# A change to a kernel

A Trainium2 kernel in raw Bass. Each change is traced through the code before it is run; then its result is given, and at the end why.

## The inputs

The reference program's inputs, by name, type and shape:

~~~text
L0_attn_x: float32 [4, 512, 128]
L0_attn_Wq: float32 [128, 128]
L0_attn_Wk: float32 [8, 128]
L0_attn_Wv: float32 [8, 128]
L0_attn_Wf: float32 [128, 128]
L0_attn_bf: float32 [128]
L0_ffn_gate_kernel: float32 [128, 16]
L0_ffn_gate_bias: float32 [16]
L0_ffn_w_gate: float32 [16, 128, 64]
L0_ffn_w_up: float32 [16, 128, 64]
L0_ffn_w_down: float32 [16, 64, 128]
L0_ffn_sw_gate: float32 [128, 128]
L0_ffn_sw_up: float32 [128, 128]
L0_ffn_sw_down: float32 [128, 128]
~~~

## The kernel

This version passes the check below. Parts that the changes do not touch are left out, as marked.

~~~python
from contextlib import ExitStack
import concourse.bass as bass
from concourse import mybir
ALU = mybir.AluOpType
ACT = mybir.ActivationFunctionType
AX = mybir.AxisListType
F32 = mybir.dt.float32
F32R = mybir.dt.float32r
P = 128
NB, SEQ, D = 4, 512, 128
NT = SEQ // P
E, M = 16, 64
CH = E * M // P + 1
NP2 = CH - 1
GROUPS, TOP_GROUPS, TOP_K, ROUTE_SCALE = 4, 2, 4, 2.5
HD, WINDOW = 8, 32
NH = D // HD
EPS = 1e-5
BR = P // 2 + 1
UNITS = 2 * NB
PICKED = -1e30
MASKED = -2.0 ** 100
G4 = 4
NG = NB * G4
B32, B64 = SEQ // 32, SEQ // 64
W32, W64 = 96, 128
PAD = 32
KROW = SEQ + 2 * PAD
PARTS = 3 * HD
KQ = 98
HID_LAG, DOWN_LAG = 3, 5
RING, CRING = 8, 8
PASS = NB * CH
SLOTS = PASS + DOWN_LAG
FFN1, ATTN, FFN2 = 0, 1, 2
def timeline():
    order = [(FFN1, s) for s in range(PASS)]
    late = [(FFN1, s) for s in range(PASS, SLOTS)]
    for t in range(NG + 3):
        order.append((ATTN, t))
        order += late[2 * t:2 * t + 2]
    order += [(FFN2, 0), (ATTN, NG + 3)]
    order += [(FFN2, s) for s in range(1, SLOTS)]
    return order
TIMELINE = timeline()
X_STATS = {(FFN1, 0): 1, (FFN1, 7): 2, (FFN1, 16): 3, (ATTN, 9): 4, (ATTN, 14): 5, (FFN2, 7): 6, (FFN2, 16): 7}
X_NORM = {(FFN1, 2): 1, (FFN1, 9): 2, (FFN1, 18): 3, (ATTN, 11): 4, (ATTN, 16): 5, (FFN2, 9): 6, (FFN2, 18): 7}
X_COLUMNS = {(FFN1, 3): 1, (FFN1, 10): 2, (FFN1, 19): 3, (ATTN, 12): 4, (FFN2, 1): 5, (FFN2, 10): 6, (FFN2, 19): 7}
LOGITS = {(FFN1, 4): 1, (FFN1, 11): 2, (FFN1, 20): 3, (ATTN, 13): 4, (FFN2, 2): 5, (FFN2, 11): 6, (FFN2, 20): 7}
ROUTE_STEPS = 21
ROUTE = {(FFN1, 0): (0, 0, 6), (FFN1, 1): (0, 6, 12), (FFN1, 2): (0, 12, 17), (FFN1, 3): (0, 17, 21),
         (FFN1, 5): (1, 0, 6), (FFN1, 6): (1, 6, 12), (FFN1, 7): (1, 12, 17), (FFN1, 8): (1, 17, 21),
         (ATTN, 14): (4, 0, 7), (ATTN, 15): (4, 7, 14), (ATTN, 16): (4, 14, 21)}
for _kind, _first in ((FFN1, 2), (FFN2, 5)):
    for _r in range(_first, _first + 2 + (_kind == FFN2)):
        _s = 3 + CH * (_r - _first) + (CH if _kind == FFN1 else 0)
        for _i, (_a, _b) in enumerate(((0, 4), (4, 8), (8, 12), (12, 16), (16, 21))):
            ROUTE[(_kind, _s + _i)] = (_r, _a, _b)
COMB = {(FFN1, 4): 0, (FFN1, 9): 1, (FFN1, 17): 2, (FFN1, 26): 3, (ATTN, 17): 4, (FFN2, 8): 5, (FFN2, 17): 6,
        (FFN2, 26): 7}
Y_COPY = {(FFN1, 15): 0, (FFN1, 24): 1, (FFN1, 33): 2, (ATTN, 3): 3, (FFN2, 15): 4, (FFN2, 24): 5, (FFN2, 33): 6}
Y_ROWS = {(FFN1, 16): 0, (FFN1, 25): 1, (FFN1, 34): 2, (ATTN, 3): 3, (FFN2, 16): 4, (FFN2, 25): 5, (FFN2, 34): 6}
XA_STATS = {(FFN1, 19): 0, (FFN1, 30): 1, (ATTN, 1): 2, (ATTN, 5): 3}
XA_NORM = {(FFN1, 20): 0, (FFN1, 31): 1, (ATTN, 2): 2, (ATTN, 6): 3}
XA_COLUMNS = {(FFN1, 22): 0, (ATTN, 0): 1, (ATTN, 4): 2, (ATTN, 8): 3}
Q_PROJ = {(FFN1, 24): 0, (ATTN, 1): 1, (ATTN, 5): 2, (ATTN, 9): 3}
KV_PROJ = {(FFN1, 25): 0, (ATTN, 1): 1, (ATTN, 5): 2, (ATTN, 9): 3}
V_ROWS = {(FFN1, 27): 0, (ATTN, 2): 1, (ATTN, 6): 2, (ATTN, 10): 3}
Q_SPREAD = {(FFN1, 32): (0, 0), (FFN1, 34): (0, 1), (ATTN, 3): (1, 0), (ATTN, 4): (1, 1), (ATTN, 7): (2, 0),
            (ATTN, 8): (2, 1), (ATTN, 11): (3, 0), (ATTN, 12): (3, 1)}
PROJECT = {(ATTN, 7): 0, (ATTN, 11): 1, (ATTN, 15): 2, (ATTN, 19): 3}
def hids(n):
    return sum(1 for m in range(n + 1) if m % CH < NP2)
FIRST_DELAY = (3, 2, 2, 1, 1)
def chunks(kind, s, lag):
    if kind == ATTN:
        return []
    first = PASS if kind == FFN2 else 0
    def slot(n):
        return n - first + lag + (FIRST_DELAY[n] if lag and n < len(FIRST_DELAY) else 0)
    return [n for n in range(first, first + PASS) if slot(n) == s]
def windows(row, start, count, step, width):
    return bass.AP(tensor=row.tensor, offset=row.offset + start, ap=[list(row.ap[0]), [step, count], [1, width]])
def macaron(nc, x, wg, wu, wd, gk, gbias, wq, wkv, wf, bias_in, ones_in, ident_in, tri_in, mask32_in, qrows_in,
            krows_in, out):
    ctx = ExitStack()
    with ctx:
        def sb(name, shape, dt=F32):
            return ctx.enter_context(nc.sbuf_tensor(name, shape, dt))
        def ps(name, shape):
            return ctx.enter_context(nc.psum_tensor(name, shape, F32))
        def sem(name):
            return ctx.enter_context(nc.semaphore(name))
        X = sb("X", [P, NB, NT, D])
# ... lines 95 to 101 left out
        wkv_hi, wkv_lo = sb("wkv_hi", [P, P], F32R), sb("wkv_lo", [P, P], F32R)
        wf_sb = sb("wf_sb", [P, 2, D])
        bias_raw, bias_parts = sb("bias_raw", [BR, D]), sb("bias_parts", [BR, D], F32R)
        ones_raw, ones_rows = sb("ones_raw", [BR, P]), sb("ones_rows", [BR, P], F32R)
        ident = sb("ident", [P, P])
        tri = sb("tri", [P, GROUPS, GROUPS])
        half, eps, minus = sb("half", [P, NT]), sb("eps", [P, NT]), sb("minus", [P, NT])
        zeros = sb("zeros", [2 * PARTS, 2 * PAD])
        stats, mv = sb("stats", [P, NT, 6]), sb("mv", [P, NT, 2])
        var_eps, rstd = sb("var_eps", [P, NT]), sb("rstd", [P, NT])
        minus_mean, shift = sb("minus_mean", [P, NT]), sb("shift", [P, NT])
        xn = sb("xn", [P, NT, D])
        xt_hi, xt_lo = sb("xt_hi", [P, 2, SEQ], F32R), sb("xt_lo", [P, 2, SEQ], F32R)
        r_exp, r_logit_lo, r_logit = sb("r_exp", [P, NT, E]), sb("r_logit_lo", [P, NT, E]), sb("r_logit", [P, NT, E])
        r_den, r_score, r_choice = sb("r_den", [P, NT, E]), sb("r_score", [P, NT, E]), sb("r_choice", [P, NT, E])
        r_pair = sb("r_pair", [P, NT * GROUPS, 6])
        r_group = sb("r_group", [P, NT, GROUPS])
# ... lines 119 to 128 left out
        c_all = sb("c_all", [P, CRING, SEQ])
        ring = sb("ring", [P, RING, SEQ])
        y_sb = sb("y_sb", [P, SEQ])
        astats, amv = sb("astats", [P, NT, 6]), sb("amv", [P, NT, 2])
        avar_eps, arstd = sb("avar_eps", [P, NT]), sb("arstd", [P, NT])
# ... lines 134 to 155 left out
        pG, pU = ps("pG", [P, 2, SEQ]), ps("pU", [P, 2, SEQ])
        pY = ps("pY", [P, 2, SEQ])
        p0, p1 = ps("p0", [P, SEQ]), ps("p1", [P, SEQ])
        comb_dram = nc.dram_tensor("comb_dram", (2, E, SEQ), F32, kind="Internal").ap()
        q_dram = nc.dram_tensor("q_dram", (2, NH, PARTS, SEQ), F32, kind="Internal").ap()
        k_dram = nc.dram_tensor("k_dram", (2, PARTS, KROW), F32, kind="Internal").ap()
        mask32_dram = nc.dram_tensor("mask32_dram", (32, 3, W32), F32, kind="Internal").ap()
        qrows_dram = nc.dram_tensor("qrows_dram", (KQ - 2 - PARTS, 64), F32, kind="Internal").ap()
        krows_dram = nc.dram_tensor("krows_dram", (KQ - PARTS, 3, W64), F32, kind="Internal").ap()
        eye32_dram = nc.dram_tensor("eye32_dram", (32, 32), F32, kind="Internal").ap()
        x_in = [sem(f"x_in{b}") for b in range(NB)]
        wg_in, wu_in, wd_in = ([sem(f"{w}_in{i}") for i in range(3)] for w in ("wg", "wu", "wd"))
        ident_in_done, gk_in, route_in, attn_w_in, out_done = (
            sem(n) for n in ("ident_in_done", "gk_in", "route_in", "attn_w_in", "out_done"))
        rows_moved, rows_in, pads_in = sem("rows_moved"), sem("rows_in"), sem("pads_in")
        zeroed, diag_zeroed, pads_zeroed, v_zeroed = (
            sem(n) for n in ("zeroed", "diag_zeroed", "pads_zeroed", "v_zeroed"))
        gk_hi_done, gk_lo_done = sem("gk_hi_done"), sem("gk_lo_done")
        w_hi_done, w_lo_dve, w_lo_pool = sem("w_hi_done"), sem("w_lo_dve"), sem("w_lo_pool")
        wq_scaled_done, attn_hi_done, attn_lo_done = sem("wq_scaled_done"), sem("attn_hi_done"), sem("attn_lo_done")
        bias_hi_done, bias_lo_done = sem("bias_hi_done"), sem("bias_lo_done")
        stats_done, mv_done, eps_done, rstd_done, minus_done, shift_done, xn_done = (
            sem(n) for n in ("stats_done", "mv_done", "eps_done", "rstd_done", "minus_done", "shift_done", "xn_done"))
        xt_psum, xt_hi_done, xt_lo_done = sem("xt_psum"), sem("xt_hi_done"), sem("xt_lo_done")
        logits_psum, logits_lo_done, logits_done = sem("logits_psum"), sem("logits_lo_done"), sem("logits_done")
        gate_exp_done, route_step = sem("gate_exp_done"), sem("route_step")
        comb_psum, comb_t_done, comb_stored = sem("comb_psum"), sem("comb_t_done"), sem("comb_stored")
        c_in = [sem(f"c_in{e}") for e in range(CRING)]
        g_psum, u_psum, silu_done, gu_done = sem("g_psum"), sem("u_psum"), sem("silu_done"), sem("gu_done")
        hid_done, down_done = sem("hid_done"), sem("down_done")
        y_copied, y_back, x_added = sem("y_copied"), sem("y_back"), sem("x_added")
        astats_done, amv_done, aeps_done, arstd_done, acentred_done, axn_done = (
            sem(n) for n in ("astats_done", "amv_done", "aeps_done", "arstd_done", "acentred_done", "axn_done"))
        xa_psum, xa_hi_done, xa_lo_done = sem("xa_psum"), sem("xa_hi_done"), sem("xa_lo_done")
        q_psum, q_hi_done, q_lo_done = sem("q_psum"), sem("q_hi_done"), sem("q_lo_done")
# ... lines 191 to 204 left out
        def wait(eng, s, n):
            if n > 0:
                eng.wait_ge(s, n)
        def third(w, i):
            return w[:, i * 3 * P:(i + 1) * 3 * P]
        block = ctx.enter_context(nc.Block())
        @block.sync
        def _(sp):
# ... lines 213 to 226 left out
            def combine_weights(r):
                sp.wait_ge(comb_t_done, r + 1)
                sp.dma_start(comb_dram[r % 2], comb_t[:]).then_inc(comb_stored, 16)
                sp.wait_ge(comb_stored, 16 * (r + 1))
                for e in range(NP2):
                    if r > 0:
                        sp.wait_ge(hid_done, hids(CH * (r - 1) + e))
                    sp.dma_start(c_all[:, e], comb_dram[r % 2, 2 * e:2 * e + 2].unsqueeze(0)
                                 .to_broadcast([M, 2, SEQ])).then_inc(c_in[e], 16)
            def store_q(a):
                dst = q_dram[a % 2]
                if a >= 2:
                    for g in (G4 * a - 6, G4 * a - 5):
                        sp.wait_ge(q_t_in[g % 2], 16 * (g // 2 + 1))
                sp.wait_ge(q_hi_done, a + 1)
                sp.dma_start(dst[:, 0:HD], q_hi[:].bitcast(F32)).then_inc(q_stored, 16)
                sp.dma_start(dst[:, HD:2 * HD], q_hi[:].bitcast(F32)).then_inc(q_stored, 16)
                sp.wait_ge(q_lo_done, a + 1)
                sp.dma_start(dst[:, 2 * HD:3 * HD], q_lo[:].bitcast(F32)).then_inc(q_stored, 16)
            def store_k(a):
                dst = k_dram[a % 2, :, PAD:PAD + SEQ]
                if a >= 2:
                    sp.wait_ge(k_t_in[G4 - 1], 16 * (a - 1))
                sp.wait_ge(k_hi_done, a + 1)
                sp.dma_start(dst[0:HD], k_hi[:].bitcast(F32)).then_inc(k_stored, 16)
                sp.dma_start(dst[2 * HD:3 * HD], k_hi[:].bitcast(F32)).then_inc(k_stored, 16)
                sp.wait_ge(k_lo_done, a + 1)
                sp.dma_start(dst[HD:2 * HD], k_lo[:].bitcast(F32)).then_inc(k_stored, 16)
            def load_k_diag(a, h):
                sp.wait_ge(k_stored, 48 * (a + 1))
                if a > 0:
                    sp.wait_ge(s_psum, 2 * (G4 * (a - 1) + 2 * h + 2))
                for j in range(4):
                    sp.dma_start(k_diag[PARTS * j:PARTS * (j + 1), h, :, j, :].bitcast(F32),
                                 windows(k_dram[a % 2], 32 * h * B32 // 2, B32 // 2, 32, W32))\
                        .then_inc(k_diag_in[h], 16)
            def load_q_stage(a):
                sp.wait_ge(q_stored, 48 * (a + 1))
                wait(sp, q_rep_done, 2 * a)
                rows = q_dram[a % 2].rearrange("(c j) r t -> j r c t", j=4)
                for j in range(4):
                    sp.dma_start(q_stage[PARTS * j:PARTS * (j + 1)].bitcast(F32), rows[j]).then_inc(q_stage_in, 16)
            def load_q_t(n):
                a, g = divmod(n, G4)
                sp.wait_ge(q_stored, 48 * (a + 1))
                if n > 1:
                    sp.wait_ge(st_psum, 4 * (n - 1))
                sp.dma_start(q_t[0:PARTS, n % 2].bitcast(F32), q_dram[a % 2].rearrange("h r t -> r h t")
                             [:, :, P * g:P * (g + 1)]).then_inc(q_t_in[n % 2], 16)
            def load_k_t(a, g):
                sp.wait_ge(k_stored, 48 * (a + 1))
                if a > 0:
                    sp.wait_ge(st_psum, 4 * (G4 * (a - 1) + g + 1))
                sp.dma_start(k_t[0:PARTS, 2 * g:2 * g + 2].bitcast(F32),
                             windows(k_dram[a % 2], P * g, 2, 64, W64)).then_inc(k_t_in[g], 16)
            def store_out(b):
                sp.wait_ge(x_added, NB + b + 1)
                sp.dma_start(out_t[b], X[:, b]).then_inc(out_done, 16)
# ... lines 285 to 297 left out
            sp.wait_ge(rows_moved, 4 * 16)
            sp.wait_ge(pads_zeroed, 1)
            k_all = k_dram.rearrange("u r t -> (u r) t")
            sp.dma_start(windows(k_all, 0, 2, PAD + SEQ, PAD), zeros[:].rearrange("p (s k) -> p s k", s=2))\
# ... lines 302 to 308 left out
            combine_weights(2)
            sp.wait_ge(diag_zeroed, 1)
            sp.dma_start(q_rep[4 * PARTS:P].bitcast(F32).rearrange("p h b c q -> p (h b c) q"),
                         eye32_dram.unsqueeze(1).to_broadcast([32, 4 * B32, 32])).then_inc(rows_in, 16)
# ... lines 313 to 363 left out
                tiles = slice(h * NT // 2, (h + 1) * NT // 2)
                sp.dma_start(out_t[NB - 1][:, tiles], X[:, NB - 1, tiles]).then_inc(out_done, 16)
            sp.wait_ge(out_done, 16 * (NB + 1))
        @block.gpsimd
        def _(pool):
            pool.memset(half[:], -0.5).then_inc(zeroed, 1)
            pool.memset(eps[:], EPS).then_inc(zeroed, 1)
            pool.memset(minus[:], -1.0).then_inc(zeroed, 1)
            pool.memset(r_masked[:], PICKED).then_inc(zeroed, 1)
            pool.memset(comb[:], 0.0).then_inc(zeroed, 1)
            def rstd_of(r):
                pool.wait_ge(mv_done, NT * (r + 1))
                pool.tensor_tensor(var_eps[:], mv[:, :, 1], eps[:], ALU.add).then_inc(eps_done, 1)
                wait(pool, xn_done, NT * r)
                pool.tensor_tensor(minus_mean[:], mv[:, :, 0], minus[:], ALU.mult).then_inc(minus_done, 1)
                pool.wait_ge(eps_done, r + 1)
                pool.tensor_tensor(rstd[:], var_eps[:], half[:], ALU.pow).then_inc(rstd_done, 1)
                pool.wait_ge(rstd_done, r + 1)
                pool.wait_ge(minus_done, r + 1)
                pool.tensor_tensor(shift[:], minus_mean[:], rstd[:], ALU.mult).then_inc(shift_done, 1)
            def normalize_attention(a):
                pool.wait_ge(amv_done, NT * (a + 1))
                pool.tensor_tensor(avar_eps[:], amv[:, :, 1], eps[:], ALU.add).then_inc(aeps_done, 1)
                wait(pool, xa_psum, a)
                pool.tensor_tensor(axn[:], X[:, a], amv[:, :, 0:1].to_broadcast([P, NT, D]), ALU.subtract)\
                    .then_inc(acentred_done, 1)
                pool.wait_ge(aeps_done, a + 1)
                pool.tensor_tensor(arstd[:], avar_eps[:], half[:], ALU.pow).then_inc(arstd_done, 1)
                pool.wait_ge(arstd_done, a + 1)
                pool.wait_ge(acentred_done, a + 1)
                pool.tensor_tensor(axn[:], axn[:], arstd[:].unsqueeze(2).to_broadcast([P, NT, D]), ALU.mult)\
                    .then_inc(axn_done, 1)
            def hid(n):
                pool.wait_ge(gu_done, n + 1)
                pool.wait_ge(c_in[n % CH], 16 * (n // CH + 1))
                pool.tensor_tensor(ring[:, n % RING], ring[:, n % RING], c_all[:, n % CH], ALU.mult)\
                    .then_inc(hid_done, 1)
            def max_rows(n):
                pool.wait_ge(m_t_done, n + 1)
                wait(pool, st_psum, 4 * (n - 1))
                for part in range(2):
                    pool.dma_start(q_t[KQ - 2 + part:KQ - 1 + part, n % 2].bitcast(F32)
                                   .rearrange("p h t -> p (h t)").rearrange("p (r q) -> p r q", q=32),
                                   max_t[part:P:2, n % 2]).then_inc(m_in[n % 2], 16)
            def spread_q(a, h):
                pool.wait_ge(q_stage_in, 64 * (a + 1))
                if a > 0:
                    pool.wait_ge(s_psum, 2 * (G4 * (a - 1) + 2 * h + 2))
                pool.tensor_copy(q_rep[0:4 * PARTS, h].rearrange("p b c q -> p c b q"),
                                 q_stage[:, :, SEQ // 2 * h:SEQ // 2 * (h + 1)].bitcast(F32)
                                 .rearrange("p c (b q) -> p c b q", q=32)).then_inc(q_rep_done, 1)
            pool.wait_ge(zeroed, 5)
            rstd_of(0)
            pool.memset(zeros[:], 0.0).then_inc(pads_zeroed, 1)
            pool.memset(k_diag[:].bitcast(F32), 0.0).then_inc(diag_zeroed, 1)
            pool.memset(v_one[:], 0.0).then_inc(zeroed, 1)
            pool.wait_ge(zeroed, 6)
            pool.memset(v_one[:, :, :, HD:HD + 1], 1.0).then_inc(zeroed, 1)
            for i in (1, 2):
                pool.wait_ge(w_hi_done, 2 * i + 1)
                pool.tensor_tensor(third(wg_lo, i), third(wg_raw, i), third(wg_hi, i).bitcast(F32), ALU.subtract)\
                    .then_inc(w_lo_pool, 1)
            for slot in TIMELINE:
                kind, t = slot
                if slot in X_STATS:
                    rstd_of(X_STATS[slot])
                for n in chunks(kind, t, HID_LAG):
                    if n % CH < NP2:
                        hid(n)
                if slot in XA_NORM:
                    normalize_attention(XA_NORM[slot])
                if kind == ATTN and 1 <= t <= NG:
# ... lines 436 to 439 left out
        def _(act):
            def normalize(r):
                act.wait_ge(shift_done, r + 1)
                wait(act, xt_psum, r)
                for t in range(NT):
                    act.activation(xn[:, t], X[:, r % NB, t], ACT.Identity, bias=shift[:, t:t + 1],
                                   scale=rstd[:, t:t + 1]).then_inc(xn_done, 1)
            def columns_hi(r):
                act.wait_ge(xt_psum, r + 1)
                wait(act, u_psum, CH * (r - 1))
                act.activation(xt_hi[:, r % 2], p0[:], ACT.Copy).then_inc(xt_hi_done, 1)
            def logits_lo(r):
                act.wait_ge(logits_psum, r + 1)
                act.activation(r_logit_lo[:], p0[:, 0:NT * 2 * E].rearrange("p (t h e) -> p t h e", t=NT, h=2)
                               [:, :, 1, :], ACT.Copy).then_inc(logits_lo_done, 1)
            def gate_exp(r):
                act.wait_ge(logits_done, r + 1)
                act.activation(r_exp[:], r_logit[:], ACT.Exp, scale=-1.0).then_inc(gate_exp_done, 1)
            def combine_columns(r):
                act.wait_ge(comb_psum, r + 1)
                wait(act, comb_stored, 16 * r)
                act.activation(comb_t[:], p1[0:E, :], ACT.Copy).then_inc(comb_t_done, 1)
            def silu(n):
                act.wait_ge(g_psum, n + 1)
                wait(act, down_done, n - RING + 1)
                act.activation(ring[:, n % RING], pG[:, n % 2], ACT.Silu).then_inc(silu_done, 1)
            def copy_y(u):
                act.wait_ge(down_done, CH * (u + 1))
                wait(act, y_back, u)
                act.activation(y_sb[:], pY[:, u % 2], ACT.Copy).then_inc(y_copied, 1)
            def attention_weights():
                act.wait_ge(attn_w_in, 5 * 16)
                act.mul(wq_scaled, wq_raw, float(HD) ** -0.5).then_inc(wq_scaled_done, 1)
                act.activation(wkv_hi[:], wkv_raw, ACT.Copy).then_inc(attn_hi_done, 1)
                act.activation(bias_parts[:], bias_raw[:], ACT.Copy).then_inc(bias_hi_done, 1)
                act.activation(ones_rows[:], ones_raw[:], ACT.Copy).then_inc(bias_hi_done, 1)
                act.wait_ge(wq_scaled_done, 1)
                act.activation(wq_hi[:], wq_scaled, ACT.Copy).then_inc(attn_hi_done, 1)
            def attention_columns(a):
                act.wait_ge(xa_psum, a + 1)
                wait(act, kv_psum, a)
                act.activation(xa_hi[:], p0[:], ACT.Copy).then_inc(xa_hi_done, 1)
            def q_high(a):
                act.wait_ge(q_psum, a + 1)
                wait(act, q_stored, 48 * a)
                act.activation(q_hi[:], p0[:], ACT.Copy).then_inc(q_hi_done, 1)
            def kv_high(a):
                act.wait_ge(kv_psum, a + 1)
                wait(act, k_stored, 48 * a)
                act.activation(k_hi[:], p0[0:HD, :], ACT.Copy).then_inc(k_hi_done, 1)
                wait(act, v_psum, a)
                act.activation(v_cols[32:64, PAD:PAD + SEQ], p0[32:64, :], ACT.Copy).then_inc(v_cols_done, 1)
            def exps(n, i):
                act.wait_ge(st_psum, 4 * n + i + 1)
                wait(act, pv_psum, n - 1)
                act.activation(probs[:, n % 2, i], pU[:, i % 2], ACT.Exp).then_inc(exp_done, 1)
            def copy_o(n):
                act.wait_ge(pv_psum, n + 1)
                wait(act, back_psum, n)
                act.activation(o_raw[:], pY[:, 0], ACT.Copy).then_inc(o_copied, 1)
            def output_columns(n):
                act.wait_ge(ot_psum, n + 1)
                wait(act, attn_psum, n // G4)
                act.activation(o_t[:, n % G4], p1[:, 0:P], ACT.Copy).then_inc(ot_copied, 1)
# ... lines 504 to 507 left out
            def weights_hi(i):
                act.wait_ge(wg_in[i], 16)
                act.activation(third(wg_hi, i), third(wg_raw, i), ACT.Copy).then_inc(w_hi_done, 1)
                act.wait_ge(wu_in[i], 16)
                act.activation(third(wu_hi, i), third(wu_raw, i), ACT.Copy).then_inc(w_hi_done, 1)
# ... lines 513 to 518 left out
            for slot in TIMELINE:
# ... lines 520 to 549 left out
                if slot in COMB:
                    combine_columns(COMB[slot])
            for h in range(2):
                cols = slice(h * SEQ // 2, (h + 1) * SEQ // 2)
                act.wait_ge(down_done, CH * UNITS)
                act.wait_ge(y_back, UNITS - 1)
                act.activation(y_sb[:, cols], pY[:, (UNITS - 1) % 2, cols], ACT.Copy).then_inc(y_copied, 1)
        @block.vector
        def _(dve):
            def layernorm(r):
                if r < NB:
                    dve.wait_ge(x_in[r], 16)
                else:
                    dve.wait_ge(attn_added, r - NB + 1)
                for t in range(NT):
                    dve.bn_stats(stats[:, t], X[:, r % NB, t]).then_inc(stats_done, 1)
                dve.wait_ge(stats_done, NT * (r + 1))
                wait(dve, shift_done, r)
                for t in range(NT):
                    dve.bn_aggr(mv[:, t], stats[:, t]).then_inc(mv_done, 1)
            def attention_layernorm(a):
                dve.wait_ge(x_added, a + 1)
                for t in range(NT):
                    dve.bn_stats(astats[:, t], X[:, a, t]).then_inc(astats_done, 1)
                dve.wait_ge(astats_done, NT * (a + 1))
                wait(dve, axn_done, a)
                for t in range(NT):
                    dve.bn_aggr(amv[:, t], astats[:, t]).then_inc(amv_done, 1)
            def columns_lo(r):
                dve.wait_ge(xt_hi_done, r + 1)
                dve.tensor_tensor(xt_lo[:, r % 2], p0[:], xt_hi[:, r % 2].bitcast(F32), ALU.subtract)\
                    .then_inc(xt_lo_done, 1)
            def sum_logits(r):
                dve.wait_ge(logits_lo_done, r + 1)
                dve.tensor_tensor(r_logit[:], p0[:, 0:NT * 2 * E].rearrange("p (t h e) -> p t h e", t=NT, h=2)
                                  [:, :, 0, :], r_logit_lo[:], ALU.add).then_inc(logits_done, 1)
            def route(run, k):
                if k == 1:
# ... lines 588 to 594 left out
                if k == 1:
                    ins = dve.tensor_scalar(r_den[:], r_exp[:], 1.0, None, ALU.add)
                elif k == 2:
                    ins = dve.reciprocal(r_score[:], r_den[:])
# ... lines 599 to 648 left out
            def gu(n):
                dve.wait_ge(silu_done, n + 1)
                dve.wait_ge(u_psum, n + 1)
                dve.tensor_tensor(ring[:, n % RING], ring[:, n % RING], pU[:, n % 2], ALU.mult).then_inc(gu_done, 1)
            def add_ffn(u):
                dve.wait_ge(y_back, u + 1)
                slab = X[:, u % NB].rearrange("p t d -> p (t d)")
                dve.scalar_tensor_tensor(slab, p1[:], 0.5, slab, ALU.mult, ALU.add).then_inc(x_added, 1)
            def attention_weights_lo():
                dve.wait_ge(attn_hi_done, 1)
                dve.tensor_tensor(wkv_lo[:], wkv_raw, wkv_hi[:].bitcast(F32), ALU.subtract).then_inc(attn_lo_done, 1)
                dve.wait_ge(attn_hi_done, 2)
                dve.tensor_tensor(wq_lo[:], wq_scaled, wq_hi[:].bitcast(F32), ALU.subtract).then_inc(attn_lo_done, 1)
                dve.wait_ge(bias_hi_done, 1)
                dve.tensor_tensor(bias_parts[BR - 1:BR, :], bias_raw[BR - 1:BR, :],
                                  bias_parts[BR - 1:BR, :].bitcast(F32), ALU.subtract).then_inc(bias_lo_done, 1)
            def attention_columns_lo(a):
                dve.wait_ge(xa_hi_done, a + 1)
                dve.tensor_tensor(xa_lo[:], p0[:], xa_hi[:].bitcast(F32), ALU.subtract).then_inc(xa_lo_done, 1)
            def q_low(a):
                dve.wait_ge(q_hi_done, a + 1)
                dve.tensor_tensor(q_lo[:], p0[:], q_hi[:].bitcast(F32), ALU.subtract).then_inc(q_lo_done, 1)
            def k_low(a):
                dve.wait_ge(v_cols_done, a + 1)
                dve.tensor_tensor(k_lo[:], p0[0:HD, :], k_hi[:].bitcast(F32), ALU.subtract).then_inc(k_lo_done, 1)
            def v_rows(a):
                dve.wait_ge(v_psum, a + 1)
                wait(dve, pv_psum, G4 * (a - 1))
                dve.tensor_copy(v_one[:, a % 2, :, 0:HD], p0[:, 0:B64 * 32].rearrange("p (i d) -> p i d", d=32)
                                [:, :, 0:HD]).then_inc(v_done, 1)
            def negated_max(n, h):
                dve.wait_ge(s_psum, 2 * n + h + 1)
                wait(dve, m_lo_done, n)
                dve.tensor_reduce(neg_max[:, :, 2 * h:2 * h + 2].rearrange("p j b -> p b j"),
                                  pG[:, :, 0:4 * W32].rearrange("p b (j k) -> p b j k", j=4), AX.X, ALU.max,
                                  negate=True).then_inc(max_done, 1)
            def max_columns(n):
                dve.wait_ge(max_done, 2 * n + 2)
                wait(dve, m_t_done, n)
                dve.tensor_copy(max_parts[:, :, :, 0].bitcast(F32R), neg_max[:]).then_inc(m_hi_done, 1)
                dve.wait_ge(m_hi_done, n + 1)
                dve.tensor_tensor(max_parts[:, :, :, 1], neg_max[:], max_parts[:, :, :, 0], ALU.subtract)\
                    .then_inc(m_lo_done, 1)
                dve.wait_ge(m_lo_done, n + 1)
                wait(dve, m_in[n % 2], 32 * (n // 2))
                dve.transpose(max_t[:, n % 2], max_parts[:].rearrange("p j b h -> p (j b h)")).then_inc(m_t_done, 1)
            def output_rows(n):
                back = pY[:, 1].rearrange("p (s r) -> p s r", r=32)
                dve.wait_ge(back_psum, n + 1)
                dve.reciprocal(o_inv[:], back[:, :, HD]).then_inc(o_inv_done, 1)
                dve.wait_ge(o_inv_done, n + 1)
                wait(dve, ot_psum, n)
                dve.tensor_tensor(o_norm[:], back[:, :, 0:HD], o_inv[:].unsqueeze(2).to_broadcast([P, 16, HD]),
                                  ALU.mult).then_inc(o_norm_done, 1)
            def add_attention(a):
                slab = X[:, a].rearrange("p t d -> p (t d)")
                dve.wait_ge(attn_psum, a + 1)
                dve.tensor_tensor(slab, p0[:], slab, ALU.add).then_inc(attn_added, 1)
            dve.memset(v_cols[32:64, 0:PAD], 0.0).then_inc(v_zeroed, 1)
            dve.memset(v_cols[32:64, PAD + SEQ:KROW], 0.0).then_inc(v_zeroed, 1)
            layernorm(0)
            dve.wait_ge(gk_hi_done, 1)
            dve.tensor_tensor(gk_parts[:, 1], gk_raw[:], gk_parts[:, 0].bitcast(F32), ALU.subtract)\
                .then_inc(gk_lo_done, 1)
            dve.wait_ge(w_hi_done, 1)
            dve.tensor_tensor(third(wg_lo, 0), third(wg_raw, 0), third(wg_hi, 0).bitcast(F32), ALU.subtract)\
                .then_inc(w_lo_dve, 1)
            columns_lo(0)
            dve.wait_ge(w_hi_done, 2)
            dve.tensor_tensor(third(wu_lo, 0), third(wu_raw, 0), third(wu_hi, 0).bitcast(F32), ALU.subtract)\
                .then_inc(w_lo_dve, 1)
            sum_logits(0)
            dve.wait_ge(zeroed, 5)
            dve.wait_ge(route_in, 32)
            for slot in TIMELINE:
                kind, t = slot
                if slot in ROUTE:
                    r, lo, hi = ROUTE[slot]
                    for k in range(lo + 1, hi + 1):
                        route(r, k)
                for n in chunks(kind, t, 0):
                    gu(n)
                if kind == FFN1 and t in (0, 1):
                    dve.wait_ge(w_hi_done, 4 + 2 * t)
                    dve.tensor_tensor(third(wu_lo, t + 1), third(wu_raw, t + 1), third(wu_hi, t + 1).bitcast(F32),
                                      ALU.subtract).then_inc(w_lo_dve, 1)
                if kind == ATTN and t < NG:
                    negated_max(t, 0)
                if slot in X_STATS:
                    layernorm(X_STATS[slot])
                if slot in X_COLUMNS:
                    columns_lo(X_COLUMNS[slot])
                if slot in LOGITS:
                    sum_logits(LOGITS[slot])
                if slot == (FFN1, 18):
                    attention_weights_lo()
                if slot in XA_STATS:
# ... lines 746 to 754 left out
                if kind == ATTN and t < NG:
                    negated_max(t, 1)
                    max_columns(t)
                if slot in KV_PROJ:
                    k_low(KV_PROJ[slot])
                if slot == (FFN1, 27):
                    dve.wait_ge(zeroed, 7)
                if slot in V_ROWS:
                    v_rows(V_ROWS[slot])
                if slot in PROJECT:
                    add_attention(PROJECT[slot])
            for h in range(2):
                tiles = X[:, NB - 1, h * NT // 2:(h + 1) * NT // 2].rearrange("p t d -> p (t d)")
                dve.wait_ge(y_back, UNITS + h)
                dve.scalar_tensor_tensor(tiles, (p0, p1)[h][:, 0:SEQ // 2], 0.5, tiles, ALU.mult, ALU.add)\
                    .then_inc(x_added, 1)
        @block.tensor
        def _(pe):
            def three(dst, w_hi, w_lo, x_hi, x_lo):
                pe.matmul(dst, w_hi, x_hi, start=True, stop=False)
                pe.matmul(dst, w_lo, x_hi, start=False, stop=False)
                return pe.matmul(dst, w_hi, x_lo, start=False, stop=True)
            def columns(r):
                pe.wait_ge(xn_done, NT * (r + 1))
                if r == 4:
                    pe.wait_ge(attn_added, 2)
                elif r == 5:
                    pe.wait_ge(attn_added, 4)
                else:
                    wait(pe, logits_done, r)
                for t in range(NT):
                    ins = pe.transpose(p0[:, P * t:P * (t + 1)], xn[:, t], ident[:])
                ins.then_inc(xt_psum, 1)
            def logits(r):
                pe.wait_ge(xt_hi_done, r + 1)
                pe.wait_ge(xt_lo_done, r + 1)
                for t in range(NT):
                    tok = slice(P * t, P * (t + 1))
                    dst = p0[:, 2 * E * t:2 * E * (t + 1)]
                    parts = gk_parts[:].rearrange("p h e -> p (h e)")
                    pe.matmul(dst, xt_hi[:, r % 2, tok], parts, start=True, stop=False)
                    ins = pe.matmul(dst, xt_lo[:, r % 2, tok], parts, start=False, stop=True)
                ins.then_inc(logits_psum, 1)
# ... lines 798 to 825 left out
            def up(n):
                u, e = divmod(n, CH)
                if n in (0, 3, 6):
                    pe.wait_ge(w_lo_dve, 2 + n // 3)
                if n == PASS:
                    pe.wait_ge(exp_done, 4 * NG)
                wait(pe, gu_done, n - 1)
                cols = slice(P * e, P * (e + 1))
                three(pU[:, n % 2], wu_hi[:, cols], wu_lo[:, cols], xt_hi[:, u % 2], xt_lo[:, u % 2])\
                    .then_inc(u_psum, 1)
# ... lines 836 to 851 left out
            def y_to_rows(u):
                pe.wait_ge(y_copied, u + 1)
                if u == 3:
                    pe.wait_ge(x_added, 3)
                else:
                    pe.wait_ge(comb_t_done, u + 2)
                for t in range(NT):
                    cols = slice(P * t, P * (t + 1))
                    ins = pe.transpose(p1[:, cols], y_sb[:, cols], ident[:])
                ins.then_inc(y_back, 1)
            def attention_to_columns(a):
                pe.wait_ge(axn_done, a + 1)
                if a == 0:
                    pe.wait_ge(logits_done, NB)
                elif a < 3:
                    pe.wait_ge(v_done, a)
                else:
                    pe.wait_ge(attn_added, 1)
                for t in range(NT):
                    ins = pe.transpose(p0[:, P * t:P * (t + 1)], axn[:, t], ident[:])
                ins.then_inc(xa_psum, 1)
            def q_proj(a):
                if a == 0:
                    pe.wait_ge(attn_lo_done, 2)
                pe.wait_ge(xa_hi_done, a + 1)
                pe.wait_ge(xa_lo_done, a + 1)
                three(p0[:], wq_hi[:], wq_lo[:], xa_hi[:], xa_lo[:]).then_inc(q_psum, 1)
            def kv_proj(a):
                pe.wait_ge(q_lo_done, a + 1)
                three(p0[:], wkv_hi[:], wkv_lo[:], xa_hi[:], xa_lo[:]).then_inc(kv_psum, 1)
            def v_to_rows(a):
                if a == 0:
                    pe.wait_ge(v_zeroed, 2)
                pe.wait_ge(v_cols_done, a + 1)
                pe.wait_ge(k_lo_done, a + 1)
                for i in range(B64):
                    ins = pe.transpose(p0[:, 32 * i:32 * (i + 1)], v_cols[32:64, 64 * i:64 * i + W64],
                                       ident[32:64, 32:64])
                ins.then_inc(v_psum, 1)
# ... lines 891 to 905 left out
            def key_scores(n, i):
                a, g = divmod(n, G4)
                b, heads = divmod(i, 2)
                if i == 0:
                    pe.wait_ge(q_t_in[n % 2], 16 * (n // 2 + 1))
                    pe.wait_ge(k_t_in[g], 16 * (a + 1))
                    pe.wait_ge(m_in[n % 2], 32 * (n // 2 + 1))
                if n == 0 and i == 0:
                    pe.wait_ge(gu_done, PASS)
                wait(pe, exp_done, 4 * n + i - 1)
                pe.matmul(pU[:, i % 2], k_t[:, 2 * g + b], q_t[:, n % 2, 8 * heads:8 * heads + 8, 64 * b:64 * (b + 1)],
                          start=True, stop=True).then_inc(st_psum, 1)
            def weighted_values(n):
                a, g = divmod(n, G4)
# ... lines 920 to 931 left out
            def output_to_rows(n):
                pe.wait_ge(o_copied, n + 1)
                wait(pe, o_norm_done, n)
                if n == 0:
                    pe.wait_ge(y_copied, 4)
                for c in range(4):
                    ins = pe.transpose(pY[:, 1, P * c:P * (c + 1)], o_raw[:, P * c:P * (c + 1)], ident[:])
                ins.then_inc(back_psum, 1)
            def output_to_columns(n):
                pe.wait_ge(o_norm_done, n + 1)
                if n == 0:
                    pe.wait_ge(x_added, 4)
                elif n == 14:
                    pe.wait_ge(comb_t_done, 5)
                else:
                    pe.wait_ge(ot_copied, n)
                pe.transpose(p1[:, 0:P], o_norm[:].rearrange("p s d -> p (s d)"), ident[:]).then_inc(ot_psum, 1)
            def project(a):
# ... lines 950 to 960 left out
                pe.matmul(p0[:].rearrange("p (t d) -> p t d", d=D), ones_rows[:],
                          bias_parts[:].unsqueeze(1).to_broadcast([BR, NT, D]), start=True, stop=False)
                for g in range(G4):
                    for i in range(2):
                        for b in range(2):
                            rows = slice(64 * b, 64 * (b + 1))
                            ins = pe.matmul(p0[rows, P * g:P * (g + 1)], o_t[rows, g, 64 * i:64 * (i + 1)],
                                            wf_sb[rows, i], start=False, stop=g == G4 - 1 and i == 1)
                ins.then_inc(attn_psum, 1)
            pe.wait_ge(ident_in_done, 16)
            columns(0)
            pe.wait_ge(gk_lo_done, 1)
            logits(0)
            for slot in TIMELINE:
                kind, t = slot
                for n in chunks(kind, t, 0):
                    gate(n)
                    up(n)
                if kind == ATTN and t < NG:
                    scores(t, 0)
                if slot in X_COLUMNS:
                    columns(X_COLUMNS[slot])
                if slot in LOGITS:
                    logits(LOGITS[slot])
                if slot in Y_ROWS:
                    y_to_rows(Y_ROWS[slot])
                if slot in COMB and kind != ATTN:
                    combine_to_columns(COMB[slot])
                if slot in XA_COLUMNS:
                    attention_to_columns(XA_COLUMNS[slot])
# ... lines 991 to 1024 left out
def kernel(**inputs):
# ... lines 1026 to 1028 left out
    def a(name):
        return np.asarray(inputs[name])
    def put(z):
        return np.ascontiguousarray(z)
# ... lines 1033 to 1043 left out
    def band(queries, width, first_key, limit):
        q = np.arange(queries)[:, None]
        k = np.arange(width)[None, :] - WINDOW
        ok = (np.abs(q - k) <= WINDOW) & (k >= first_key) & (k < limit)
        return np.where(ok, 0.0, MASKED).astype(np.float32)
# ... lines 1049 to 1066 left out
    args = [nc.dram_tensor(n, z.shape, mybir.dt.from_np(z.dtype), kind="ExternalInput").ap()
            for n, z in arrays.items()]
    out = nc.dram_tensor("out", (NB * SEQ, D), F32, kind="ExternalOutput").ap()
# ... lines 1070 to 1073 left out
~~~

## The check

Each version is built for the chip and then run in the instruction-level simulator with its race detector on. The run must end, and the outputs must be finite and agree with the reference within bounds. A version can fail by a data race, a semaphore race, a deadlock, NaN or inf, wrong values, a read of memory that it has not written, or a refusal by the build. The simulator fills memory that was never written with NaN and refuses most reads of bytes that still belong to an earlier tile.

## Change 1, to the kernel above

~~~diff
--- before.py
+++ after.py
@@ -43,20 +43,20 @@
     order += [(FFN2, s) for s in range(1, SLOTS)]
     return order
 TIMELINE = timeline()
-X_STATS = {(FFN1, 0): 1, (FFN1, 7): 2, (FFN1, 16): 3, (ATTN, 9): 4, (ATTN, 14): 5, (FFN2, 7): 6, (FFN2, 16): 7}
-X_NORM = {(FFN1, 2): 1, (FFN1, 9): 2, (FFN1, 18): 3, (ATTN, 11): 4, (ATTN, 16): 5, (FFN2, 9): 6, (FFN2, 18): 7}
-X_COLUMNS = {(FFN1, 3): 1, (FFN1, 10): 2, (FFN1, 19): 3, (ATTN, 12): 4, (FFN2, 1): 5, (FFN2, 10): 6, (FFN2, 19): 7}
-LOGITS = {(FFN1, 4): 1, (FFN1, 11): 2, (FFN1, 20): 3, (ATTN, 13): 4, (FFN2, 2): 5, (FFN2, 11): 6, (FFN2, 20): 7}
+X_STATS = {(FFN1, 1): 1, (FFN1, 7): 2, (FFN1, 16): 3, (ATTN, 9): 4, (ATTN, 14): 5, (FFN2, 7): 6, (FFN2, 16): 7}
+X_SHIFT = {(FFN1, 2): 1, (FFN1, 8): 2, (FFN1, 17): 3, (ATTN, 10): 4, (ATTN, 15): 5, (FFN2, 8): 6, (FFN2, 17): 7}
+X_NORM = {(FFN1, 3): 1, (FFN1, 9): 2, (FFN1, 18): 3, (ATTN, 11): 4, (ATTN, 16): 5, (FFN2, 9): 6, (FFN2, 18): 7}
+X_COLUMNS = {(FFN1, 4): 1, (FFN1, 10): 2, (FFN1, 19): 3, (ATTN, 12): 4, (FFN2, 1): 5, (FFN2, 10): 6, (FFN2, 19): 7}
+LOGITS = {(FFN1, 5): 1, (FFN1, 11): 2, (FFN1, 20): 3, (ATTN, 13): 4, (FFN2, 2): 5, (FFN2, 11): 6, (FFN2, 20): 7}
 ROUTE_STEPS = 21
-ROUTE = {(FFN1, 0): (0, 0, 6), (FFN1, 1): (0, 6, 12), (FFN1, 2): (0, 12, 17), (FFN1, 3): (0, 17, 21),
-         (FFN1, 5): (1, 0, 6), (FFN1, 6): (1, 6, 12), (FFN1, 7): (1, 12, 17), (FFN1, 8): (1, 17, 21),
+ROUTE = {(FFN1, 0): (0, 0, 21), (FFN1, 6): (1, 0, 8), (FFN1, 7): (1, 8, 15), (FFN1, 8): (1, 15, 21),
          (ATTN, 14): (4, 0, 7), (ATTN, 15): (4, 7, 14), (ATTN, 16): (4, 14, 21)}
 for _kind, _first in ((FFN1, 2), (FFN2, 5)):
     for _r in range(_first, _first + 2 + (_kind == FFN2)):
         _s = 3 + CH * (_r - _first) + (CH if _kind == FFN1 else 0)
         for _i, (_a, _b) in enumerate(((0, 4), (4, 8), (8, 12), (12, 16), (16, 21))):
             ROUTE[(_kind, _s + _i)] = (_r, _a, _b)
-COMB = {(FFN1, 4): 0, (FFN1, 9): 1, (FFN1, 17): 2, (FFN1, 26): 3, (ATTN, 17): 4, (FFN2, 8): 5, (FFN2, 17): 6,
+COMB = {(FFN1, 3): 0, (FFN1, 9): 1, (FFN1, 17): 2, (FFN1, 26): 3, (ATTN, 17): 4, (FFN2, 8): 5, (FFN2, 17): 6,
         (FFN2, 26): 7}
 Y_COPY = {(FFN1, 15): 0, (FFN1, 24): 1, (FFN1, 33): 2, (ATTN, 3): 3, (FFN2, 15): 4, (FFN2, 24): 5, (FFN2, 33): 6}
 Y_ROWS = {(FFN1, 16): 0, (FFN1, 25): 1, (FFN1, 34): 2, (ATTN, 3): 3, (FFN2, 16): 4, (FFN2, 25): 5, (FFN2, 34): 6}
@@ -105,11 +105,10 @@
         ones_raw, ones_rows = sb("ones_raw", [BR, P]), sb("ones_rows", [BR, P], F32R)
         ident = sb("ident", [P, P])
         tri = sb("tri", [P, GROUPS, GROUPS])
-        half, eps, minus = sb("half", [P, NT]), sb("eps", [P, NT]), sb("minus", [P, NT])
+        half = sb("half", [P, NT])
         zeros = sb("zeros", [2 * PARTS, 2 * PAD])
         stats, mv = sb("stats", [P, NT, 6]), sb("mv", [P, NT, 2])
-        var_eps, rstd = sb("var_eps", [P, NT]), sb("rstd", [P, NT])
-        minus_mean, shift = sb("minus_mean", [P, NT]), sb("shift", [P, NT])
+        var_eps, rstd, shift = sb("var_eps", [P, NT]), sb("rstd", [P, NT]), sb("shift", [P, NT])
         xn = sb("xn", [P, NT, D])
         xt_hi, xt_lo = sb("xt_hi", [P, 2, SEQ], F32R), sb("xt_lo", [P, 2, SEQ], F32R)
         r_exp, r_logit_lo, r_logit = sb("r_exp", [P, NT, E]), sb("r_logit_lo", [P, NT, E]), sb("r_logit", [P, NT, E])
@@ -168,14 +167,14 @@
         ident_in_done, gk_in, route_in, attn_w_in, out_done = (
             sem(n) for n in ("ident_in_done", "gk_in", "route_in", "attn_w_in", "out_done"))
         rows_moved, rows_in, pads_in = sem("rows_moved"), sem("rows_in"), sem("pads_in")
-        zeroed, diag_zeroed, pads_zeroed, v_zeroed = (
-            sem(n) for n in ("zeroed", "diag_zeroed", "pads_zeroed", "v_zeroed"))
+        zeroed, diag_zeroed, pads_zeroed, v_zeroed, warm = (
+            sem(n) for n in ("zeroed", "diag_zeroed", "pads_zeroed", "v_zeroed", "warm"))
         gk_hi_done, gk_lo_done = sem("gk_hi_done"), sem("gk_lo_done")
         w_hi_done, w_lo_dve, w_lo_pool = sem("w_hi_done"), sem("w_lo_dve"), sem("w_lo_pool")
         wq_scaled_done, attn_hi_done, attn_lo_done = sem("wq_scaled_done"), sem("attn_hi_done"), sem("attn_lo_done")
         bias_hi_done, bias_lo_done = sem("bias_hi_done"), sem("bias_lo_done")
-        stats_done, mv_done, eps_done, rstd_done, minus_done, shift_done, xn_done = (
-            sem(n) for n in ("stats_done", "mv_done", "eps_done", "rstd_done", "minus_done", "shift_done", "xn_done"))
+        stats_done, mv_done, eps_done, rstd_done, shift_done, xn_done = (
+            sem(n) for n in ("stats_done", "mv_done", "eps_done", "rstd_done", "shift_done", "xn_done"))
         xt_psum, xt_hi_done, xt_lo_done = sem("xt_psum"), sem("xt_hi_done"), sem("xt_lo_done")
         logits_psum, logits_lo_done, logits_done = sem("logits_psum"), sem("logits_lo_done"), sem("logits_done")
         gate_exp_done, route_step = sem("gate_exp_done"), sem("route_step")
@@ -367,29 +366,18 @@
         @block.gpsimd
         def _(pool):
             pool.memset(half[:], -0.5).then_inc(zeroed, 1)
-            pool.memset(eps[:], EPS).then_inc(zeroed, 1)
-            pool.memset(minus[:], -1.0).then_inc(zeroed, 1)
             pool.memset(r_masked[:], PICKED).then_inc(zeroed, 1)
             pool.memset(comb[:], 0.0).then_inc(zeroed, 1)
             def rstd_of(r):
-                pool.wait_ge(mv_done, NT * (r + 1))
-                pool.tensor_tensor(var_eps[:], mv[:, :, 1], eps[:], ALU.add).then_inc(eps_done, 1)
+                pool.wait_ge(eps_done, r + 1)
                 wait(pool, xn_done, NT * r)
-                pool.tensor_tensor(minus_mean[:], mv[:, :, 0], minus[:], ALU.mult).then_inc(minus_done, 1)
-                pool.wait_ge(eps_done, r + 1)
                 pool.tensor_tensor(rstd[:], var_eps[:], half[:], ALU.pow).then_inc(rstd_done, 1)
-                pool.wait_ge(rstd_done, r + 1)
-                pool.wait_ge(minus_done, r + 1)
-                pool.tensor_tensor(shift[:], minus_mean[:], rstd[:], ALU.mult).then_inc(shift_done, 1)
             def normalize_attention(a):
-                pool.wait_ge(amv_done, NT * (a + 1))
-                pool.tensor_tensor(avar_eps[:], amv[:, :, 1], eps[:], ALU.add).then_inc(aeps_done, 1)
+                pool.wait_ge(aeps_done, a + 1)
+                pool.tensor_tensor(arstd[:], avar_eps[:], half[:], ALU.pow).then_inc(arstd_done, 1)
                 wait(pool, xa_psum, a)
                 pool.tensor_tensor(axn[:], X[:, a], amv[:, :, 0:1].to_broadcast([P, NT, D]), ALU.subtract)\
                     .then_inc(acentred_done, 1)
-                pool.wait_ge(aeps_done, a + 1)
-                pool.tensor_tensor(arstd[:], avar_eps[:], half[:], ALU.pow).then_inc(arstd_done, 1)
-                pool.wait_ge(arstd_done, a + 1)
                 pool.wait_ge(acentred_done, a + 1)
                 pool.tensor_tensor(axn[:], axn[:], arstd[:].unsqueeze(2).to_broadcast([P, NT, D]), ALU.mult)\
                     .then_inc(axn_done, 1)
@@ -412,12 +400,12 @@
                 pool.tensor_copy(q_rep[0:4 * PARTS, h].rearrange("p b c q -> p c b q"),
                                  q_stage[:, :, SEQ // 2 * h:SEQ // 2 * (h + 1)].bitcast(F32)
                                  .rearrange("p c (b q) -> p c b q", q=32)).then_inc(q_rep_done, 1)
-            pool.wait_ge(zeroed, 5)
+            pool.wait_ge(zeroed, 3)
             rstd_of(0)
             pool.memset(zeros[:], 0.0).then_inc(pads_zeroed, 1)
             pool.memset(k_diag[:].bitcast(F32), 0.0).then_inc(diag_zeroed, 1)
             pool.memset(v_one[:], 0.0).then_inc(zeroed, 1)
-            pool.wait_ge(zeroed, 6)
+            pool.wait_ge(zeroed, 4)
             pool.memset(v_one[:, :, :, HD:HD + 1], 1.0).then_inc(zeroed, 1)
             for i in (1, 2):
                 pool.wait_ge(w_hi_done, 2 * i + 1)
@@ -567,6 +555,13 @@
                 wait(dve, shift_done, r)
                 for t in range(NT):
                     dve.bn_aggr(mv[:, t], stats[:, t]).then_inc(mv_done, 1)
+                dve.wait_ge(mv_done, NT * (r + 1))
+                wait(dve, rstd_done, r)
+                dve.tensor_scalar(var_eps[:], mv[:, :, 1], EPS, None, ALU.add).then_inc(eps_done, 1)
+            def shift_of(r):
+                dve.wait_ge(rstd_done, r + 1)
+                dve.scalar_tensor_tensor(shift[:], mv[:, :, 0], -1.0, rstd[:], ALU.mult, ALU.mult)\
+                    .then_inc(shift_done, 1)
             def attention_layernorm(a):
                 dve.wait_ge(x_added, a + 1)
                 for t in range(NT):
@@ -575,6 +570,8 @@
                 wait(dve, axn_done, a)
                 for t in range(NT):
                     dve.bn_aggr(amv[:, t], astats[:, t]).then_inc(amv_done, 1)
+                dve.wait_ge(amv_done, NT * (a + 1))
+                dve.tensor_scalar(avar_eps[:], amv[:, :, 1], EPS, None, ALU.add).then_inc(aeps_done, 1)
             def columns_lo(r):
                 dve.wait_ge(xt_hi_done, r + 1)
                 dve.tensor_tensor(xt_lo[:, r % 2], p0[:], xt_hi[:, r % 2].bitcast(F32), ALU.subtract)\
@@ -704,9 +701,11 @@
                 slab = X[:, a].rearrange("p t d -> p (t d)")
                 dve.wait_ge(attn_psum, a + 1)
                 dve.tensor_tensor(slab, p0[:], slab, ALU.add).then_inc(attn_added, 1)
+            dve.memset(ring[:, 0], 0.0).then_inc(warm, 1)
             dve.memset(v_cols[32:64, 0:PAD], 0.0).then_inc(v_zeroed, 1)
             dve.memset(v_cols[32:64, PAD + SEQ:KROW], 0.0).then_inc(v_zeroed, 1)
             layernorm(0)
+            shift_of(0)
             dve.wait_ge(gk_hi_done, 1)
             dve.tensor_tensor(gk_parts[:, 1], gk_raw[:], gk_parts[:, 0].bitcast(F32), ALU.subtract)\
                 .then_inc(gk_lo_done, 1)
@@ -718,7 +717,7 @@
             dve.tensor_tensor(third(wu_lo, 0), third(wu_raw, 0), third(wu_hi, 0).bitcast(F32), ALU.subtract)\
                 .then_inc(w_lo_dve, 1)
             sum_logits(0)
-            dve.wait_ge(zeroed, 5)
+            dve.wait_ge(zeroed, 3)
             dve.wait_ge(route_in, 32)
             for slot in TIMELINE:
                 kind, t = slot
@@ -736,6 +735,8 @@
                     negated_max(t, 0)
                 if slot in X_STATS:
                     layernorm(X_STATS[slot])
+                if slot in X_SHIFT:
+                    shift_of(X_SHIFT[slot])
                 if slot in X_COLUMNS:
                     columns_lo(X_COLUMNS[slot])
                 if slot in LOGITS:
@@ -758,7 +759,7 @@
                 if slot in KV_PROJ:
                     k_low(KV_PROJ[slot])
                 if slot == (FFN1, 27):
-                    dve.wait_ge(zeroed, 7)
+                    dve.wait_ge(zeroed, 5)
                 if slot in V_ROWS:
                     v_rows(V_ROWS[slot])
                 if slot in PROJECT:
@@ -967,6 +968,9 @@
                             ins = pe.matmul(p0[rows, P * g:P * (g + 1)], o_t[rows, g, 64 * i:64 * (i + 1)],
                                             wf_sb[rows, i], start=False, stop=g == G4 - 1 and i == 1)
                 ins.then_inc(attn_psum, 1)
+            pe.wait_ge(warm, 1)
+            for _ in range(6):
+                pe.matmul(pY[:, 1], ring[:, 0, 0:P], ring[:, 0], start=True, stop=True)
             pe.wait_ge(ident_in_done, 16)
             columns(0)
             pe.wait_ge(gk_lo_done, 1)
~~~

### Trace

1. The hunks, in order.
 - Tables: X_STATS for run 1 goes to (FFN1,1), and X_SHIFT is new. X_NORM, X_COLUMNS and LOGITS for run 1 go to slots 3, 4 and 5. ROUTE run 0 is whole in slot 0 and run 1 is in slots 6 to 8. COMB 0 is at slot 3.
 - Buffers `eps`, `minus` and `minus_mean` go. Semaphore `minus_done` goes and `warm` comes.
 - Pool: two memsets go, `rstd_of` keeps only the pow, `normalize_attention` is reordered, and the `zeroed` waits are renumbered.
 - DVE: `layernorm` and `attention_layernorm` add epsilon, `shift_of` is new, and there is a memset of `ring[:, 0]`. The `zeroed` waits become 3 and 5.
 - PE: six matmuls from `ring[:, 0]` into `pY[:, 1]`.

2. Table collisions. The generated ROUTE slots are FFN1 12..16 (run 2), FFN1 21..25 (run 3), and FFN2 3..7, 12..16 and 21..25. The literal slots 0, 6, 7 and 8 are disjoint from them. Run 0 covers steps 1..21; run 1 covers 1..8, 9..15 and 16..21. No step is lost or repeated.

3. Counts of `zeroed`. half, r_masked and comb give 3. Pool waits for 3, later zeroes `v_one` (4), waits for 4, then writes the ones column (5). DVE waits for 3 before its loop, and a fourth increment cannot stand in for a missing one because Pool itself waited for 3. DVE waits for 5 at (FFN1,27). All printed waits agree with the total.

4. Run 0 of the norm. DVE: four bn_stats, wait `stats_done` 4, four bn_aggr, wait `mv_done` 4, tensor_scalar into `var_eps`, `eps_done` 1. Pool: `wait_ge(eps_done, 1)`, and `half` is covered by zeroed 3; pow gives `rstd_done` 1. DVE `shift_of(0)` waits `rstd_done` 1 and writes `shift`, so `shift_done` is 1. ACT `normalize(0)` waits for that. Its read of `rstd` is ordered through DVE. The values are unchanged: (mean * -1) * rstd.

5. Can run r overwrite something still being read?
 - `mv`: its readers are the epsilon add and `shift_of(r-1)`, both on DVE. `wait(dve, shift_done, r)` stands before bn_aggr, and shift r-1 followed the rstd that needed the epsilon add.
 - `var_eps`: `wait(dve, rstd_done, r)` covers Pool's pow.
 - `rstd`: its readers are ACT's normalize and DVE's shift. Pool waits `xn_done` 4r, and those activations waited for `shift_done` r, so both are finished.
 - `shift`: `shift_of(r)` has no wait on `xn_done`. Its `rstd_done` r+1 comes from a pow issued after Pool waited `xn_done` 4r, which closes ACT's reads. For r = 5 the numbers are rstd_done 6 and xn_done 20.

6. Slot order, first trips. Layernorm(1) is in DVE slot 1, Pool's `rstd_of(1)` in its slot 1, shift in DVE slot 2, the X_NORM entry in slot 3, columns in PE slot 4, `columns_lo(1)` in DVE slot 4, logits in slot 5, route(1) in slot 6. Each step waits only on its own or earlier slots. `columns(1)` waits `logits_done` 1, already given. Chunk 9 is the first to use `xt_hi[:, 1]`, in slot 9.

7. Does the new DVE stall on Pool make a ring? Slot 8: `shift_of(2)` waits `rstd_done` 3, from Pool slot 7. Pool slot 6 holds hid(0) and hid(1) (0+3+3 and 1+3+2), which need gu_done 2 and c_in from COMB slot 3. Pool slot 7 opens with rstd_of(2), which needs eps_done 3 from DVE slot 7 and xn_done 8. `silu(8)` needs down_done 1; down(0) belongs to slot 5+3 = 8 and needs hid(0) of Pool slot 6. Nothing points back to DVE slot 8.

8. Middle and late trips. At (ATTN,10) DVE waits `rstd_done` 5. Pool gives it at (ATTN,9) after eps_done 5 (DVE slot 9) and xn_done 16. At (ATTN,15) it is rstd_done 6, from Pool slot 14, with xn_done 20 from normalize(4). In FFN2 the entries at 7/8 and 16/17 repeat the pattern: run 7 needs xn_done 28 from run 6. Layernorm(5) at (ATTN,14) needs shift_done 5, issued at slot 10. No cycle appears in the printed calls.

9. Run 0's route now sits wholly before gu(0). PE's up(3) needs w_lo_dve 3, issued by DVE after gu(0), and up(6) needs 4 from slot 1; both only come later in time. Step 1 of route 0 was already in slot 0. The waits of route and combine_to_columns are left out; the printed order puts combine 0 (slot 3) before run 1's last steps (slot 8).

10. `normalize_attention` loses `wait_ge(arstd_done, a + 1)`. The final multiply reads `arstd`, written by the pow two Pool instructions earlier. Is the pow finished? Between them stands the subtract, and Pool waits `acentred_done` a+1. The Trainium skill (GPSIMD reference) warns that consecutive Pool instructions are no barrier between cores, but says a core starts the next one only after finishing its share, and that completion joins all eight with written data landed. So the subtract's completion implies every core had finished the pow. The multiply also reads each partition on the core that owns it. On ACT the kernel leans on a like order: `k_low` waits `v_cols_done` yet reads `k_hi`. The remaining doubt is only how strictly the detector models Pool.

11. Other attention hazards. The early pow overwrites `arstd`, read by multiply a-1: aeps_done a+1 follows DVE's `wait(dve, axn_done, a)`. The same wait covers `avar_eps`, and `amv` read by the subtract. Its write is ordered by amv_done 4(a+1) before the epsilon add. `axn` keeps its `xa_psum` wait.

12. Warm-up. DVE fills all 512 columns of `ring[:, 0]`; PE waits `warm` 1. Operands are [128,128] and [128,512] F32, the output is one 2 KiB bank, and the engine writes PSUM, which is legal. Can silu(0) overwrite the ring while it is read? It waits `g_psum` 1, from gate(0), issued after the six; the Trainium skill's TensorE page says MATMULs start and complete in program order. That chain also orders the DVE memset before ACT's write. Nothing reads `pY[:, 1]` before run 1's down and `copy_y(1)`. The bits left set matter only if down's first matmul lacks start; down is left out, but it must reset for later reuse of the same bank anyway.

13. Operand forms. `tensor_scalar(..., EPS, None, ALU.add)` matches the r_den form, and scalar_tensor_tensor has scalar then second tensor as in `add_ffn`. Both SBUF inputs of `shift_of` start at partition 0. No printed line still names a deleted buffer or semaphore.

14. Weighing. No fault was met. The riskiest access is the multiply reading `arstd` without its own wait, closed by `pool.wait_ge(acentred_done, a + 1)` on a later Pool instruction. Next is the reuse of `ring[:, 0]`, closed by `act.wait_ge(g_psum, n + 1)`. The forecast is a pass, with the detector's treatment of Pool order as the main doubt.

Verdict before the run: it passes the check (chance of passing: 84 in 100).

### Result

The version passed the check. It also gave the right result on a Trainium2 chip.

## Why change 1 passed

A near version deadlocked:

~~~text
DeadlockException: Deadlock detected!
simulate(): machine quiescent with 33 timeline(s) still parked — deadlock:
  core 0 I-1481: parked on SemWait { wait: SyncWait { sync_type: semaphore, id: 139, ant_name: Some("rstd_done"), wait_mode: sem_ge_imm, wait_value: Some(1), wait_reg: None }, receive_overhead_ns: 7 }
  core 0 I-2672: parked on SemWait { wait: SyncWait { sync_type: semaphore, id: 141, ant_name: Some("xn_done"), wait_mode: sem_ge_imm, wait_value: Some(4), wait_reg: None }, receive_overhead_ns: 29 }
[cut]
~~~

From that version to this one:

~~~diff
--- before.py
+++ after.py
@@ -401,4 +401,6 @@
                                  q_stage[:, :, SEQ // 2 * h:SEQ // 2 * (h + 1)].bitcast(F32)
                                  .rearrange("p c (b q) -> p c b q", q=32)).then_inc(q_rep_done, 1)
+            pool.wait_ge(zeroed, 3)
+            rstd_of(0)
             pool.memset(zeros[:], 0.0).then_inc(pads_zeroed, 1)
             pool.memset(k_diag[:].bitcast(F32), 0.0).then_inc(diag_zeroed, 1)
@@ -412,4 +414,6 @@
             for slot in TIMELINE:
                 kind, t = slot
+                if slot in X_STATS:
+                    rstd_of(X_STATS[slot])
                 for n in chunks(kind, t, HID_LAG):
                     if n % CH < NP2:
~~~

The change moves the layernorm's epsilon add and shift from Pool to DVE and leaves only the pow on Pool, so each run now goes from DVE to Pool and back, and that handshake is where the near version broke. DVE's `layernorm` now ends by writing `var_eps` and raising `eps_done`. `shift_of` then waits `dve.wait_ge(rstd_done, r + 1)`. The only instruction that raises `rstd_done` is the pow in Pool's `rstd_of`. So each `shift_of(r)` needs one `rstd_of(r)` call: `rstd_of(0)` before the memset of `zeros`, and `rstd_of(X_STATS[slot])` in the loop for runs 1 to 7.

The near version lacks both calls. Its message names a wait on `rstd_done` for 1, which is `shift_of(0)`, and a wait on `xn_done` for 4, which is `columns(0)` with NT = 4. Without the pow there is no `shift_done`, so ACT's normalize never raises `xn_done`. The rule, that a wait needs an increment that is really issued, comes from the code and the message.

In this version the calls are present and no ring forms: `rstd_of(r)` waits only for `eps_done` r + 1, given by `layernorm(r)` before `shift_of(r)`, and for `xn_done` 4r from the earlier run. Buffer reuse is held by `wait(dve, rstd_done, r)` and `wait(pool, xn_done, NT * r)`.

The trace in hindsight. The forecast was right. Steps 4, 6 and 7 decided it: they follow `rstd_done` from Pool's pow to DVE's `shift_of`, and the near version fails exactly where that producer is missing. Step 5 closes the buffer reuse.

Step 10 is true of the code: `k_low` waits `v_cols_done` yet reads `k_hi`, and the pow stands two Pool instructions before the multiply. 

The pass settles step 10's doubt about the detector and Pool order for this case, and the chip run gave the right result. Steps 9 and 12 rested partly on left-out lines: route, combine_to_columns, gate and down.

To carry over. When a change moves part of a calculation to another engine, match each new wait with the call that issues its increment, for the first run and for the loop, and check that this call waits only on earlier work.
